# Attention pipeline: value products issued two units behind the scores, four-slot probability buffers, and the attention transpose, output projection and residual add rescheduled on every engine

A Trainium2 kernel in raw Bass, reviewed for correctness before it was run.

## The reference

~~~python
import numpy as np
import jax
import jax.numpy as jnp
def _softmax(x, axis=-1):
    return jax.nn.softmax(x, axis=axis)
def _gelu(x):
    return jax.nn.gelu(x, approximate=True)
def _silu(x):
    return jax.nn.silu(x)
def _sigmoid(x):
    return jax.nn.sigmoid(x)
def _layernorm(x, axis=-1, eps=1e-05):
    m = jnp.mean(x, axis=axis, keepdims=True)
    v = jnp.var(x, axis=axis, keepdims=True)
    return (x - m) / jnp.sqrt(v + eps)
def _scatter_add(tgt, idx, src, axis=0):
    return tgt.at[idx].add(src)
def _segment_sum(src, seg, n):
    return jax.ops.segment_sum(src, seg, n)
kernel_name = 'mk_xattn_ffn_d2_seqx_r8_af16db'
def setup_inputs(seed: int=0):
    np.random.seed(seed)
    _w = jnp.asarray
    def _rec_inputs():
        import jax
        import jax.numpy as jnp
        _rk = jax.random.key(seed)
        x = 7.22e-05 + 1 * jax.random.normal(jax.random.fold_in(_rk, 1), (32, 128, 128), jnp.float32)
        _lenS = 128 - jax.random.randint(jax.random.fold_in(_rk, 7), (32,), 0, max(1, 128 // 4) + 1, jnp.int32)
        _lenS2 = 128 - jax.random.randint(jax.random.fold_in(_rk, 8), (32,), 0, max(1, 128 // 4) + 1, jnp.int32)
        _ctx_1024P = jax.random.normal(jax.random.fold_in(_rk, 11), (32, 16, 128), jnp.float32)
        _ctx_1024c = jax.random.dirichlet(jax.random.fold_in(_rk, 511), 0.3 * jnp.ones((16,), jnp.float32), (32, 128))
        _ctx_1024t = jnp.einsum('bsk,bkd->bsd', _ctx_1024c, _ctx_1024P)
        _ctx_1024t = _ctx_1024t * jax.lax.rsqrt(jnp.mean(jnp.square(_ctx_1024t)) + 1e-12) * 0.953939
        ctx_1024 = 4.13588e-05 + 0.999923 * (_ctx_1024t + 0.3 * jax.random.normal(jax.random.fold_in(_rk, 611), (32, 128, 128), jnp.float32))
        _validS = jnp.arange(128)[None, :] < _lenS[:, None]
        _validS2 = jnp.arange(128)[None, :] < _lenS2[:, None]
        _causal = jnp.tril(jnp.ones((128, 128), dtype=bool))
        mask_BxS2_fk1 = jnp.where(jnp.broadcast_to(_validS2[:, :], (32, 128)), 1.0, 0.0).astype(jnp.float32)
        return (x, ctx_1024, mask_BxS2_fk1)
    x, ctx_1024, mask_BxS2_fk1 = _rec_inputs()
    def _L0_xattn_setup():
        import jax, jax.numpy as jnp
        import numpy as np
        D_MODEL = 128
        NHEAD = 16
        HEAD_DIM = D_MODEL // NHEAD
        key = jax.random.key(seed)
        ks = jax.random.split(key, 11)
        B, S, D = (4, 256, D_MODEL)
        scale = 1.0 / np.sqrt(D)
        inp = {'q': jax.random.normal(ks[0], (B, S, D), jnp.float32), 'k': jax.random.normal(ks[1], (B, S, D), jnp.float32), 'v': jax.random.normal(ks[2], (B, S, D), jnp.float32), 'Wq': jax.random.normal(ks[3], (D, D), jnp.float32) * scale, 'bq': jnp.zeros((D,), jnp.float32), 'Wk': jax.random.normal(ks[4], (D, D), jnp.float32) * scale, 'bk': jnp.zeros((D,), jnp.float32), 'Wv': jax.random.normal(ks[5], (D, D), jnp.float32) * scale, 'bv': jnp.zeros((D,), jnp.float32), 'Wo': jax.random.normal(ks[6], (D, D), jnp.float32) * scale, 'bo': jnp.zeros((D,), jnp.float32)}
        return inp
    _L0_xattn_all = _L0_xattn_setup()
    _L0_xattn_in = {k: v for k, v in _L0_xattn_all.items() if k in ('Wq', 'bq', 'Wk', 'bk', 'Wv', 'bv', 'Wo', 'bo')}
    del _L0_xattn_all
    def _L0_ffn_setup():
        import jax, jax.numpy as jnp
        import numpy as np
        E = 32
        K = 4
        H = 128
        I = 96
        ROUTED_SCALING_FACTOR = 1.0
        key = jax.random.key(seed)
        k0, k1, k2, k3, k4, k5 = jax.random.split(key, 6)
        return {'hidden_states': jax.random.normal(k0, (1, 256, H), jnp.float32), 'gate_w': jax.random.normal(k1, (E, H), jnp.float32) * 0.02, 'w1': jax.random.normal(k2, (E, H, I), jnp.float32) * 0.02, 'w3': jax.random.normal(k3, (E, H, I), jnp.float32) * 0.02, 'w2': jax.random.normal(k4, (E, I, H), jnp.float32) * 0.02, 'e_bias': jax.random.normal(k5, (E,), jnp.float32) * 0.02}
    _L0_ffn_all = _L0_ffn_setup()
    _L0_ffn_in = {k: v for k, v in _L0_ffn_all.items() if k in ('gate_w', 'w1', 'w3', 'w2', 'e_bias')}
    del _L0_ffn_all
    def _L1_xattn_setup():
        import jax, jax.numpy as jnp
        import numpy as np
        B, S, D = (2, 256, 128)
        H, HD = (16, 64)
        key = jax.random.key(seed)
        ks = jax.random.split(key, 10)
        inp = {'queries': jax.random.normal(ks[0], (B, S, D), jnp.float32), 'keys': jax.random.normal(ks[1], (B, S, D), jnp.float32), 'values': jax.random.normal(ks[2], (B, S, D), jnp.float32), 'ind_q': (jax.random.uniform(ks[3], (B, S)) > 0.2).astype(jnp.float32), 'ind_k': (jax.random.uniform(ks[4], (B, S)) > 0.2).astype(jnp.float32), 'ind_v': (jax.random.uniform(ks[5], (B, S)) > 0.2).astype(jnp.float32), 'Wq': jax.random.normal(ks[6], (D, H * HD), jnp.float32) / np.sqrt(D), 'Wk': jax.random.normal(ks[7], (D, H * HD), jnp.float32) / np.sqrt(D), 'Wv': jax.random.normal(ks[8], (D, H * HD), jnp.float32) / np.sqrt(D), 'Wo': jax.random.normal(ks[9], (H * HD, D), jnp.float32) / np.sqrt(H * HD)}
        return inp
    _L1_xattn_all = _L1_xattn_setup()
    _L1_xattn_in = {k: v for k, v in _L1_xattn_all.items() if k in ('Wq', 'Wk', 'Wv', 'Wo')}
    del _L1_xattn_all
    def _L1_ffn_setup():
        import jax, jax.numpy as jnp
        import numpy as np
        B, S, D = (1, 256, 128)
        E, K, H = (8, 2, 64)
        HS = 128
        key = jax.random.key(seed)
        ks = jax.random.split(key, 8)
        sc = lambda fan_in: 1.0 / np.sqrt(fan_in)
        return {'x': jax.random.normal(ks[0], (B, S, D), jnp.float32), 'gate_w': jax.random.normal(ks[1], (D, E), jnp.float32) * sc(D), 'w1': jax.random.normal(ks[2], (E, D, H), jnp.float32) * sc(D), 'w3': jax.random.normal(ks[3], (E, D, H), jnp.float32) * sc(D), 'w2': jax.random.normal(ks[4], (E, H, D), jnp.float32) * sc(H), 'ws1': jax.random.normal(ks[5], (D, HS), jnp.float32) * sc(D), 'ws3': jax.random.normal(ks[6], (D, HS), jnp.float32) * sc(D), 'ws2': jax.random.normal(ks[7], (HS, D), jnp.float32) * sc(HS)}
    _L1_ffn_all = _L1_ffn_setup()
    _L1_ffn_in = {k: v for k, v in _L1_ffn_all.items() if k in ('gate_w', 'w1', 'w3', 'w2', 'ws1', 'ws3', 'ws2')}
    del _L1_ffn_all
    return {'x': x, 'ctx_1024': ctx_1024, 'mask_BxS2_fk1': mask_BxS2_fk1, 'L0_xattn_Wq': _L0_xattn_in['Wq'], 'L0_xattn_bq': _L0_xattn_in['bq'], 'L0_xattn_Wk': _L0_xattn_in['Wk'], 'L0_xattn_bk': _L0_xattn_in['bk'], 'L0_xattn_Wv': _L0_xattn_in['Wv'], 'L0_xattn_bv': _L0_xattn_in['bv'], 'L0_xattn_Wo': _L0_xattn_in['Wo'], 'L0_xattn_bo': _L0_xattn_in['bo'], 'L0_ffn_gate_w': _L0_ffn_in['gate_w'], 'L0_ffn_w1': _L0_ffn_in['w1'], 'L0_ffn_w3': _L0_ffn_in['w3'], 'L0_ffn_w2': _L0_ffn_in['w2'], 'L0_ffn_e_bias': _L0_ffn_in['e_bias'], 'L1_xattn_Wq': _L1_xattn_in['Wq'], 'L1_xattn_Wk': _L1_xattn_in['Wk'], 'L1_xattn_Wv': _L1_xattn_in['Wv'], 'L1_xattn_Wo': _L1_xattn_in['Wo'], 'L1_ffn_gate_w': _L1_ffn_in['gate_w'], 'L1_ffn_w1': _L1_ffn_in['w1'], 'L1_ffn_w3': _L1_ffn_in['w3'], 'L1_ffn_w2': _L1_ffn_in['w2'], 'L1_ffn_ws1': _L1_ffn_in['ws1'], 'L1_ffn_ws3': _L1_ffn_in['ws3'], 'L1_ffn_ws2': _L1_ffn_in['ws2']}
def reference(x, ctx_1024, mask_BxS2_fk1, L0_xattn_Wq, L0_xattn_bq, L0_xattn_Wk, L0_xattn_bk, L0_xattn_Wv, L0_xattn_bv, L0_xattn_Wo, L0_xattn_bo, L0_ffn_gate_w, L0_ffn_w1, L0_ffn_w3, L0_ffn_w2, L0_ffn_e_bias, L1_xattn_Wq, L1_xattn_Wk, L1_xattn_Wv, L1_xattn_Wo, L1_ffn_gate_w, L1_ffn_w1, L1_ffn_w3, L1_ffn_w2, L1_ffn_ws1, L1_ffn_ws3, L1_ffn_ws2):
    import jax
    import jax.numpy as jnp
    def _L0_xattn_ref(q, k, v, Wq, bq, Wk, bk, Wv, bv, Wo, bo):
        import jax, jax.numpy as jnp
        import numpy as np
        D_MODEL = 128
        NHEAD = 16
        HEAD_DIM = D_MODEL // NHEAD
        B, S, D = q.shape
        H, Hd = (NHEAD, HEAD_DIM)
        qh = (q @ Wq.T + bq).reshape(B, S, H, Hd).transpose(0, 2, 1, 3)
        kh = (k @ Wk.T + bk).reshape(B, S, H, Hd).transpose(0, 2, 1, 3)
        vh = (v @ Wv.T + bv).reshape(B, S, H, Hd).transpose(0, 2, 1, 3)
        scores = jnp.einsum('bhqd,bhkd->bhqk', qh, kh) / jnp.sqrt(jnp.float32(Hd))
        attn = jax.nn.softmax(scores, axis=-1)
        out = jnp.einsum('bhqk,bhkd->bhqd', attn, vh)
        out = out.transpose(0, 2, 1, 3).reshape(B, S, D)
        return out @ Wo.T + bo
    def _L0_ffn_ref(hidden_states, gate_w, w1, w3, w2, e_bias):
        import jax, jax.numpy as jnp
        import numpy as np
        E = 32
        K = 4
        H = 128
        I = 96
        ROUTED_SCALING_FACTOR = 1.0
        orig_shape = hidden_states.shape
        x = hidden_states.reshape(-1, orig_shape[-1])
        T = x.shape[0]
        router_logits = x @ gate_w.T
        scores = jax.nn.sigmoid(router_logits.astype(jnp.float32))
        _, topk_ids = jax.lax.top_k(scores + e_bias[None, :], K)
        topk_w = jnp.take_along_axis(scores, topk_ids, axis=1)
        topk_w = topk_w / jnp.sum(topk_w, axis=1, keepdims=True)
        combine = jnp.zeros((T, E), jnp.float32).at[jnp.arange(T)[:, None], topk_ids].add(topk_w)
        g = jnp.einsum('th,ehi->tei', x, w1)
        u = jnp.einsum('th,ehi->tei', x, w3)
        a = jax.nn.silu(g) * u * combine[:, :, None].astype(x.dtype)
        out = jnp.einsum('tei,eih->th', a, w2)
        out = out * ROUTED_SCALING_FACTOR
        return out.reshape(orig_shape)
    def _L1_xattn_ref(queries, keys, values, ind_q, ind_k, ind_v, Wq, Wk, Wv, Wo):
        import jax, jax.numpy as jnp
        import numpy as np
        B, S, D = (2, 256, 128)
        H, HD = (16, 64)
        b, nq, _ = queries.shape
        nk = keys.shape[1]
        Q = (queries @ Wq).reshape(b, nq, H, HD).transpose(0, 2, 1, 3) * ind_q[:, None, :, None]
        K = (keys @ Wk).reshape(b, nk, H, HD).transpose(0, 2, 1, 3) * ind_k[:, None, :, None]
        V = (values @ Wv).reshape(b, nk, H, HD).transpose(0, 2, 1, 3) * ind_v[:, None, :, None]
        scores = jnp.einsum('bhqd,bhkd->bhqk', Q, K) / jnp.sqrt(jnp.float32(HD))
        attn = jax.nn.softmax(scores, axis=-1)
        attn = attn * ind_k[:, None, None, :]
        denom = jnp.sum(attn, axis=-1, keepdims=True)
        attn = attn / jnp.where(denom == 0.0, 1.0, denom)
        out = jnp.einsum('bhqk,bhkd->bhqd', attn, V)
        out = out.transpose(0, 2, 1, 3).reshape(b, nq, H * HD)
        return out @ Wo
    def _L1_ffn_ref(x, gate_w, w1, w3, w2, ws1, ws3, ws2):
        import jax, jax.numpy as jnp
        import numpy as np
        B, S, D = (1, 256, 128)
        E, K, H = (8, 2, 64)
        HS = 128
        b, s, d = x.shape
        xt = x.reshape(-1, d)
        T = xt.shape[0]
        scores = jax.nn.sigmoid(xt @ gate_w)
        top_scores, top_idx = jax.lax.top_k(scores, K)
        top_scores = top_scores / jnp.sum(top_scores, axis=-1, keepdims=True)
        dense = jnp.zeros((T, E), xt.dtype).at[jnp.arange(T)[:, None], top_idx].set(top_scores)
        h = jax.nn.silu(jnp.einsum('td,edh->teh', xt, w1)) * jnp.einsum('td,edh->teh', xt, w3)
        y = jnp.einsum('teh,ehd->ted', h, w2)
        routed = jnp.einsum('ted,te->td', y, dense)
        shared = jax.nn.silu(xt @ ws1) * (xt @ ws3) @ ws2
        return (shared + routed).reshape(b, s, d)
    x = x + _L0_xattn_ref(_layernorm(x, axis=-1), ctx_1024, ctx_1024, L0_xattn_Wq, L0_xattn_bq, L0_xattn_Wk, L0_xattn_bk, L0_xattn_Wv, L0_xattn_bv, L0_xattn_Wo, L0_xattn_bo)
    x = x + _L0_ffn_ref(_layernorm(x, axis=-1), L0_ffn_gate_w, L0_ffn_w1, L0_ffn_w3, L0_ffn_w2, L0_ffn_e_bias)
    x = x + _L1_xattn_ref(_layernorm(x, axis=-1), ctx_1024, ctx_1024, mask_BxS2_fk1, mask_BxS2_fk1, mask_BxS2_fk1, L1_xattn_Wq, L1_xattn_Wk, L1_xattn_Wv, L1_xattn_Wo)
    x = x + _L1_ffn_ref(_layernorm(x, axis=-1), L1_ffn_gate_w, L1_ffn_w1, L1_ffn_w3, L1_ffn_w2, L1_ffn_ws1, L1_ffn_ws3, L1_ffn_ws2)
    return x
_drawn_inputs = setup_inputs
def setup_inputs(seed=0):
    import zlib
    import numpy as np
    out = dict(_drawn_inputs(seed))
    spreads = {'L0_xattn_bq': (0.0, 0.1),
     'L0_xattn_bk': (0.0, 0.8),
     'L0_xattn_bv': (0.0, 0.1),
     'L0_xattn_bo': (0.0, 0.1)}
    factors = {'L0_ffn_gate_w': 6.407,
     'L0_ffn_w1': 5.309,
     'L0_ffn_w3': 5.659,
     'L0_ffn_w2': 5.843,
     'L0_ffn_e_bias': 7.376}
    for name, (base, spread) in spreads.items():
        noise = np.random.default_rng([zlib.crc32(name.encode()), seed]).standard_normal(out[name].shape)
        drawn = base * np.exp(spread * noise) if base else spread * noise
        out[name] = jnp.asarray(drawn.astype(out[name].dtype))
    for name, factor in factors.items():
        out[name] = (out[name] * factor).astype(out[name].dtype)
    return out
~~~

## The kernel before

This version passed the check below.

Parts that the change does not touch are left out, as marked.

~~~python
import concourse.bass as bass
from concourse import mybir
from contextlib import ExitStack
import math
import numpy as np
F32 = mybir.dt.float32
F32R = mybir.dt.float32r
F16 = mybir.dt.float16
ACT = mybir.ActivationFunctionType
ALU = mybir.AluOpType
AX = mybir.AxisListType
B, S, D = 32, 128, 128
P = 128
H = 16
D0, D1 = D // H, 64
GB = 4
G = B // GB
NU = 4
US = GB * NU
LEAD = 5
EPS = 1e-5
E0, I0, K0 = 32, 96, 4
E1, I1, K1, HS = 8, 64, 2, 128
TINY = 1e-37
LIFT = 64.0
LN_LIFT = math.log(LIFT)
NONE = -1e30
class Attn:
    def __init__(self, layer):
        self.layer = layer
        if layer == 0:
            self.rows, self.hd, self.nchunk = 32, D0, 4
        else:
            self.rows, self.hd, self.nchunk = 64, D1, 8
        self.scale = float(np.float32(1.0) / np.sqrt(np.float32(self.hd)))
        self.npart = P // self.rows
        self.natt = H * self.hd // 512 if layer else 1
        qk = [(kind, ch) for ch in range(self.nchunk) for kind in "qk"]
        v = [("v", n) for n in range(GB * H * self.hd // 512)] if layer else [("v", 0)]
        self.fills = [("x", 0), ("c", 0)] + qk + v
        per = len(qk) // 8
        self.slots = {1: [0, 1]}
        for n in range(len(qk)):
            self.slots.setdefault(2 + n // per, []).append(2 + n)
        for n in range(len(v)):
            self.slots.setdefault(10 + n // 2, []).append(2 + len(qk) + n)
        self.qk_done = 2 + len(qk)
    def unit(self, r):
        part = r if self.layer == 0 else r // 2
        first = 0 if self.layer == 0 else 4 * (r % 2)
        return [(first + i, part * self.rows, (first + i) * self.npart + part) for i in range(4)]
def attention(nc, mem, layer, bank, x_all, ctx_all, const, weights):
    c = Attn(layer)
    RW, HD = c.rows, c.hd
    NF = len(c.fills)
    T4 = GB * P
    def sb(name, shape, dt=F32):
        return mem.enter_context(nc.sbuf_tensor(f"{name}_l{layer}", shape, dt))
    def sem(name):
        return mem.enter_context(nc.semaphore(f"{name}_l{layer}"))
    ident = const["ident"]
    xhat = sb("xhat", [P, GB, D])
    ctxm = sb("ctxm", [P, GB, D])
    stats = sb("stats", [P, GB, 6])
    meanvar = sb("meanvar", [P, GB, 2])
    vareps = sb("vareps", [P, GB])
    invdev = sb("invdev", [P, GB])
    rstd = sb("rstd", [P, GB])
    x_hi, x_lo = sb("x_hi", [P, T4], F32R), sb("x_lo", [P, T4], F32R)
    c_hi, c_lo = sb("c_hi", [P, T4], F32R), sb("c_lo", [P, T4], F32R)
    q_a = sb("q_a", [P, 2, c.nchunk, T4], F16)
    k_a = sb("k_a", [P, 2, c.nchunk, T4], F16)
    if layer:
        q_b = sb("q_b", [P, 2, c.nchunk, T4], F16)
        k_b = sb("k_b", [P, 2, c.nchunk, T4], F16)
        mask_g = sb("mask_g", [P, 2, GB])
    else:
        rounded_qk = sb("rounded_qk", [P, 2, T4], F16)
    v_hi = sb("v_hi", [P, 2, GB, H, HD + 1], F16)
    v_lo = sb("v_lo", [P, 2, GB, H, HD + 1], F16)
    negmax = sb("negmax", [P, 2, P])
    negmax_t = sb("negmax_t", [P, 2, P], F16)
    probs = sb("probs", [P, 2, 512])
    p_hi, p_lo = sb("p_hi", [P, 2, 512], F16), sb("p_lo", [P, 2, 512], F16)
    rden = sb("rden", [P, 2, 4])
    den = sb("den", [P, 2, 4])
    att = sb("att", [P, 2, H * HD])
    att_t = sb("att_t", [P, H * HD])
    lift = sb("lift", [P, 1])
    M_BANK, T_BANK, PV_BANK, TR_BANK, PJ_BANK = [0, 1], [2, 3], 4, 5, [6, 7]
    s_stats, s_mv, s_var, s_rstd, s_xhat, s_ctx = (sem(n) for n in ("stats", "mv", "var", "rstd", "xhat", "ctx"))
    s_fill, s_upper, s_lower = sem("fill"), sem("upper"), sem("lower")
    s_max_mm, s_max = sem("max_mm"), sem("max")
    s_nmt_mm, s_nmt = sem("nmt_mm"), sem("nmt")
    s_scores, s_exp, s_exp_hi, s_exp_lo = sem("scores"), sem("exp"), sem("exp_hi"), sem("exp_lo")
    s_pv, s_den, s_rden, s_att = sem("pv"), sem("den"), sem("rden"), sem("att")
    s_att_mm, s_att_t, s_out_mm, s_x = sem("att_mm"), sem("att_t"), sem("out_mm"), sem("x")
    s_set, s_vcol = sem("set"), sem("vcol")
    s_apart = sem("apart")
    def steps(loop, prologue, body, tail):
        prologue()
        body(0, 0, first=True, last=False)
        with loop(0, G // 2 - 1) as pair:
            body(2 * pair + 1, 1, first=False, last=False)
            body(2 * pair + 2, 0, first=False, last=False)
        body(G - 1, 1, first=False, last=True)
        tail()
    def fill_bank(parity, i):
        return bank[PJ_BANK[(parity * NF + i) % 2]]
    def step_tiles(t, g):
        return t[:, bass.ds(g * (GB * D), GB * D)]
    with nc.Block() as block:
        @block.tensor
        def _(pe):
            def fill(g, parity, i):
                kind, n = c.fills[i]
                o = fill_bank(parity, i)
                if kind == "x":
                    pe.wait_ge(s_xhat, g + 1)
                if kind == "c":
                    pe.wait_ge(s_ctx, g + 1)
                if i == 2:
                    pe.wait_ge(s_lower, g * NF + 2)
                elif not (isinstance(g, int) and g == 0 and i < 2):
                    pe.wait_ge(s_lower, g * NF + i - 1)
                if kind in "xc":
                    src = xhat if kind == "x" else ctxm
                    for j in range(GB):
                        last_ = nc.tensor.transpose(o[:, j * P:(j + 1) * P], src[:, j, :], ident[:])
                elif kind in "qk":
                    w_hi, w_lo = weights["w" + kind]
                    m_hi, m_lo = (x_hi, x_lo) if kind == "q" else (c_hi, c_lo)
# ... lines 133 to 135 left out
                    last_ = nc.tensor.matmul(o[:, :], w_lo[:, cols], m_hi[:, :], start=False, stop=True)
                elif layer:
                    w_hi, w_lo = weights["wv"]
                    j, half = divmod(n, 2)
# ... lines 140 to 151 left out
                last_.then_inc(s_fill, 1)
            def maxima(u, g, parity, t, wait):
                j, r = divmod(t, NU)
                if t == 0:
                    pe.wait_ge(s_lower, g * NF + c.qk_done)
                if wait:
                    pe.wait_ge(s_max, u - 1)
                tok = slice(j * P, (j + 1) * P)
# ... lines 160 to 164 left out
                last_.then_inc(s_max_mm, 1)
            def transpose_maxima(b, j, wait):
                pe.wait_ge(s_max, NU * b + NU)
                if wait:
                    pe.wait_ge(s_x, b - 1)
                nc.tensor.transpose(bank[TR_BANK][:, 0:P], negmax[:, j % 2, :], ident[:]).then_inc(s_nmt_mm, 1)
            def scores(u, b, parity, s, wait):
                j, r = divmod(s, NU)
                if r == 0:
                    pe.wait_ge(s_nmt, b + 1)
                if wait:
                    pe.wait_ge(s_exp_hi, u - 1)
                tok = slice(j * P, (j + 1) * P)
                for i, (ch, row, _) in enumerate(c.unit(r)):
                    rows = slice(row, row + RW)
                    o = bank[T_BANK[r % 2]][:, i * P:(i + 1) * P]
                    ka, qa = k_a[rows, parity, ch, tok], q_a[rows, parity, ch, tok]
                    nc.tensor.matmul(o, ka, qa, start=True, stop=False)
                    if layer:
                        nc.tensor.matmul(o, ka, q_b[rows, parity, ch, tok], start=False, stop=False)
                        nc.tensor.matmul(o, k_b[rows, parity, ch, tok], qa, start=False, stop=False)
                    sel = const["sel"][rows, (i if layer == 0 else ch), :]
                    last_ = nc.tensor.matmul(o, sel, negmax_t[rows, j % 2, :], start=False, stop=True)
                last_.then_inc(s_scores, 1)
            def values(u, g, parity, s, wait):
                j, r = divmod(s, NU)
                if s == 0:
                    pe.wait_ge(s_lower, NF * g + NF)
                    if layer:
                        pe.wait_ge(s_vcol, g + 1)
                pe.wait_ge(s_exp_lo, u + 1)
                if wait:
                    pe.wait_ge(s_att, u)
                for i, (_, _, h) in enumerate(c.unit(r)):
                    o = bank[PV_BANK][:, i * (HD + 1):(i + 1) * (HD + 1)]
                    q = slice(i * P, (i + 1) * P)
                    nc.tensor.matmul(o, p_hi[:, r % 2, q], v_hi[:, parity, j, h, :], start=True, stop=False)
                    nc.tensor.matmul(o, p_hi[:, r % 2, q], v_lo[:, parity, j, h, :], start=False, stop=False)
                    last_ = nc.tensor.matmul(o, p_lo[:, r % 2, q], v_hi[:, parity, j, h, :], start=False, stop=True)
                last_.then_inc(s_pv, 1)
            def transpose_att(b, j, n):
                pe.wait_ge(s_att, NU * b + NU)
                if n:
                    pe.wait_ge(s_att_t, b * c.natt + n)
                for m in range(4 if layer else 1):
                    last_ = nc.tensor.transpose(bank[TR_BANK][:, m * P:(m + 1) * P],
                                                att[:, j % 2, (4 * n + m) * P:(4 * n + m + 1) * P], ident[:])
                last_.then_inc(s_att_mm, 1)
            def out(b):
                pe.wait_ge(s_att_t, b * c.natt + c.natt)
                n = H * HD // P
                o = bank[TR_BANK][:, 0:D]
                for m in range(n):
                    last_ = nc.tensor.matmul(o, att_t[:, m * P:(m + 1) * P], weights["wo"][:, m, :],
                                             start=(m == 0), stop=(layer == 1 and m == n - 1))
                if layer == 0:
                    last_ = nc.tensor.matmul(o, const["ones"][:, :], weights["bo"][:, :], start=False, stop=True)
                last_.then_inc(s_out_mm, 1)
            def prologue():
                for i in range(NF):
                    fill(0, 0, i)
                for t in range(LEAD):
                    maxima(t, 0, 0, t, wait=t >= 2)
                transpose_maxima(0, 0, wait=False)
            def body(g, parity, first, last):
                for s in range(US):
                    j, r = divmod(s, NU)
                    b, u = g * GB + j, g * US + s
                    prev = not (first and j == 0)
                    scores(u, b, parity, s, wait=not (first and s < 2))
                    if s:
                        values(u - 1, g, parity, s - 1, wait=not (first and s == 1))
                    elif not first:
                        values(u - 1, g - 1, 1 - parity, US - 1, wait=True)
                    if r == 1 and prev:
                        transpose_att(b - 1, (j - 1) % GB, 0)
                    if not last:
                        for i in c.slots.get(s, []):
                            fill(g + 1, 1 - parity, i)
                    if s + LEAD < US:
                        maxima(u + LEAD, g, parity, s + LEAD, wait=True)
                    elif not last:
                        maxima(u + LEAD, g + 1, 1 - parity, s + LEAD - US, wait=True)
                    if r == 1 and prev and c.natt == 2:
                        transpose_att(b - 1, (j - 1) % GB, 1)
                    if r == 2 and prev:
                        out(b - 1)
                    if r == NU - 1 and not (last and j == GB - 1):
                        transpose_maxima(b + 1, (j + 1) % GB, wait=prev)
            def tail():
                values(B * NU - 1, G - 1, 1, US - 1, wait=True)
                for n in range(c.natt):
                    transpose_att(B - 1, GB - 1, n)
                out(B - 1)
            steps(pe.Fori, prologue, body, tail)
        @block.scalar
        def _(act):
            def fill(g, parity, i):
                kind, n = c.fills[i]
                o = fill_bank(parity, i)
                act.wait_ge(s_fill, g * NF + i + 1)
                if kind in "xc":
                    nc.scalar.activation((x_hi if kind == "x" else c_hi)[:, :], o[:, :],
                                         ACT.Copy).then_inc(s_upper, 1)
                elif kind in "qk" and layer == 0:
                    m = "qk".index(kind)
                    nc.scalar.activation(rounded_qk[:, m, :], o[:, :], ACT.Identity,
                                         scale=const["low"][:, m:m + 1],
                                         bias=weights["low_bias"][:, 4 * m + n:4 * m + n + 1]).then_inc(s_upper, 1)
                elif kind in "qk":
                    nc.scalar.activation((q_a if kind == "q" else k_a)[:, parity, n, :], o[:, :],
                                         ACT.Copy).then_inc(s_upper, 1)
                elif layer:
                    j, half = divmod(n, 2)
                    nh = H // 2
                    nc.scalar.activation(v_hi[:, parity, j, half * nh:(half + 1) * nh, 0:HD],
                                         o[:, :].rearrange("p (h d) -> p h d", d=HD), ACT.Copy,
                                         scale=mask_g[:, parity, j:j + 1]).then_inc(s_upper, 1)
                else:
                    nc.scalar.activation(v_hi[:, parity, :, :, 0:HD].rearrange("p j h d -> p (j h) d"),
                                         o[:, :].rearrange("p (h d) -> p h d", d=HD), ACT.Copy).then_inc(s_upper, 1)
            def transposed_maxima(b, j):
                act.wait_ge(s_nmt_mm, b + 1)
                nc.scalar.activation(negmax_t[:, j % 2, :], bank[TR_BANK][:, 0:P], ACT.Copy).then_inc(s_nmt, 1)
            def exponentials(u, r, wait):
                act.wait_ge(s_scores, u + 1)
                if wait:
                    act.wait_ge(s_pv, u - 1)
                nc.scalar.activation(probs[:, r % 2, :], bank[T_BANK[r % 2]][:, :], ACT.Exp,
                                     scale=c.scale, bias=lift[:, :]).then_inc(s_exp, 1)
                nc.scalar.activation(p_hi[:, r % 2, :], bank[T_BANK[r % 2]][:, :], ACT.Exp,
                                     scale=c.scale, bias=lift[:, :]).then_inc(s_exp_hi, 1)
            def transposed_att(b, n):
                act.wait_ge(s_att_mm, b * c.natt + n + 1)
                width = 512 if layer else P
                nc.scalar.activation(att_t[:, n * 512:n * 512 + width], bank[TR_BANK][:, 0:width],
                                     ACT.Copy).then_inc(s_att_t, 1)
            def prologue():
                act.wait_ge(s_set, 1)
                if layer:
                    act.wait_ge(s_vcol, 1)
                for i in range(NF):
                    fill(0, 0, i)
                transposed_maxima(0, 0)
            def body(g, parity, first, last):
                for s in range(US):
                    j, r = divmod(s, NU)
                    b, u = g * GB + j, g * US + s
                    prev = not (first and j == 0)
                    exponentials(u, r, wait=not (first and s < 2))
                    if r == 1 and prev:
                        transposed_att(b - 1, 0)
                    if not last:
                        if layer and s == 10:
                            act.wait_ge(s_vcol, g + 2)
                            act.sem_inc(s_apart, 1)
                        for i in c.slots.get(s, []):
                            fill(g + 1, 1 - parity, i)
                    if r == 1 and prev and c.natt == 2:
                        transposed_att(b - 1, 1)
                    if r == NU - 1 and not (last and j == GB - 1):
                        transposed_maxima(b + 1, (j + 1) % GB)
            def tail():
                for n in range(c.natt):
                    transposed_att(B - 1, n)
            steps(act.Fori, prologue, body, tail)
        @block.vector
        def _(dve):
            def statistics(g):
                for j in range(GB):
                    last_ = nc.vector.bn_stats(stats[:, j, :], x_all[:, bass.ds((g * GB + j) * D, D)])
                last_.then_inc(s_stats, 1)
                dve.wait_ge(s_stats, g + 1)
                dve.sem_inc(s_apart, 1)
                for j in range(GB):
                    last_ = nc.vector.bn_aggr(meanvar[:, j, :], stats[:, j, :])
                last_.then_inc(s_mv, 1)
            def normalise(g):
                dve.wait_ge(s_rstd, g + 1)
                for j in range(GB):
                    last_ = nc.vector.tensor_scalar(xhat[:, j, :], x_all[:, bass.ds((g * GB + j) * D, D)],
                                                    meanvar[:, j, 0:1], rstd[:, j:j + 1],
                                                    ALU.subtract, ALU.mult)
                last_.then_inc(s_xhat, 1)
            def fill(g, parity, i):
                kind, n = c.fills[i]
                o = fill_bank(parity, i)
                dve.wait_ge(s_upper, g * NF + i + 1)
                if kind in "xc":
                    hi, lo = (x_hi, x_lo) if kind == "x" else (c_hi, c_lo)
                    last_ = nc.vector.tensor_tensor(lo[:, :], o[:, :], hi[:, :].bitcast(F32), ALU.subtract)
                elif kind in "qk" and layer == 0:
                    m = "qk".index(kind)
                    last_ = nc.vector.scalar_tensor_tensor(
                        (q_a if kind == "q" else k_a)[:, parity, n, :], o[:, :],
                        weights["bias"][:, 4 * m + n:4 * m + n + 1], rounded_qk[:, m, :], ALU.add, ALU.subtract)
                elif kind in "qk":
                    hi, lo = (q_a, q_b) if kind == "q" else (k_a, k_b)
                    last_ = nc.vector.tensor_tensor(lo[:, parity, n, :], o[:, :], hi[:, parity, n, :], ALU.subtract)
                elif layer:
                    j, half = divmod(n, 2)
                    heads = slice(half * (H // 2), (half + 1) * (H // 2))
                    last_ = nc.vector.scalar_tensor_tensor(
                        v_lo[:, parity, j, heads, 0:HD], o[:, :].rearrange("p (h d) -> p h d", d=HD),
                        mask_g[:, parity, j:j + 1], v_hi[:, parity, j, heads, 0:HD], ALU.mult, ALU.subtract)
                else:
                    last_ = nc.vector.tensor_tensor(
                        v_lo[:, parity, :, :, 0:HD].rearrange("p j h d -> p (j h) d"),
                        o[:, :].rearrange("p (h d) -> p h d", d=HD),
                        v_hi[:, parity, :, :, 0:HD].rearrange("p j h d -> p (j h) d"), ALU.subtract)
                last_.then_inc(s_lower, 1)
            def maxima(u, t):
                j, r = divmod(t, NU)
                dve.wait_ge(s_max_mm, u + 1)
                m0 = c.unit(r)[0][1] + (0 if layer == 0 else c.unit(r)[0][0])
                nc.vector.tensor_reduce(negmax[:, j % 2, m0:m0 + 4],
                                        bank[M_BANK[t % 2]][:, :].rearrange("p (a b) -> p a b", b=P),
                                        AX.X, ALU.max, negate=True).then_inc(s_max, 1)
            def attention_out(u, j, r):
                dve.wait_ge(s_pv, u + 1)
                o = bank[PV_BANK][:, 0:4 * (HD + 1)].rearrange("p (a b) -> p a b", b=HD + 1)
                nc.vector.tensor_scalar(den[:, r % 2, :], o[:, :, HD], TINY, None, ALU.max).then_inc(s_den, 1)
                dve.wait_ge(s_den, u + 1)
                nc.vector.reciprocal(rden[:, r % 2, :], den[:, r % 2, :]).then_inc(s_rden, 1)
                dve.wait_ge(s_rden, u + 1)
                h0 = c.unit(r)[0][2]
                dst = att[:, j % 2, :].rearrange("p (c n d) -> p c n d", n=c.npart, d=HD)
                dst = dst[:, h0 // c.npart:h0 // c.npart + 4, h0 % c.npart, :]
                nc.vector.tensor_tensor(dst, o[:, :, 0:HD],
                                        rden[:, r % 2, :].unsqueeze(2).broadcast_to([P, 4, HD]),
                                        ALU.mult).then_inc(s_att, 1)
            def add(b):
                dve.wait_ge(s_out_mm, b + 1)
                x_b = x_all[:, bass.ds(b * D, D)]
                nc.vector.tensor_tensor(x_b, bank[TR_BANK][:, 0:D], x_b, ALU.add).then_inc(s_x, 1)
            def prologue():
                nc.vector.memset(negmax[:, :, :], 0.0)
                nc.vector.memset(v_lo[:, :, :, :, HD], 0.0)
                if layer == 0:
                    nc.vector.memset(v_hi[:, :, :, :, HD], 1.0)
                nc.vector.memset(lift[:, :], LN_LIFT).then_inc(s_set, 1)
                dve.wait_ge(s_set, 1)
                statistics(0)
                normalise(0)
                for i in range(NF):
                    fill(0, 0, i)
                for t in range(LEAD):
                    maxima(t, t)
            def body(g, parity, first, last):
                for s in range(US):
                    j, r = divmod(s, NU)
                    b, u = g * GB + j, g * US + s
                    prev = not (first and j == 0)
                    if s == 0 and not last:
                        statistics(g + 1)
                    if s:
                        attention_out(u - 1, (s - 1) // NU, (s - 1) % NU)
                    elif not first:
                        attention_out(u - 1, GB - 1, NU - 1)
                    if not last:
                        for i in c.slots.get(s, []):
                            fill(g + 1, 1 - parity, i)
                    if not (last and s + LEAD >= US):
                        maxima(u + LEAD, (s + LEAD) % US)
                    if s == 0 and not last:
                        normalise(g + 1)
                    if r == 2 and prev:
                        add(b - 1)
            def tail():
                attention_out(B * NU - 1, GB - 1, NU - 1)
                add(B - 1)
            steps(dve.Fori, prologue, body, tail)
        @block.gpsimd
        def _(pool):
            def deviation(g):
                pool.wait_ge(s_mv, g + 1)
                nc.gpsimd.tensor_tensor(vareps[:, :], meanvar[:, :, 1], const["eps"][:, :].broadcast_to([P, GB]),
                                        ALU.add).then_inc(s_var, 1)
                pool.wait_ge(s_var, (2 if layer else 1) * g + 1)
                nc.gpsimd.tensor_tensor((invdev if layer else rstd)[:, :], vareps[:, :],
                                        const["power"][:, :].broadcast_to([P, GB]),
                                        ALU.pow).then_inc(s_var if layer else s_rstd, 1)
                if layer:
                    pool.wait_ge(s_var, 2 * g + 2)
                    pool.sem_inc(s_apart, 1)
                    nc.gpsimd.tensor_tensor(rstd[:, :], invdev[:, :], const["mask"][:, bass.ds(g * GB, GB)],
                                            ALU.mult).then_inc(s_rstd, 1)
            def context(g, parity, wait, values=False):
                if wait:
                    pool.wait_ge(s_fill, (g - 1) * NF + 2)
                    pool.sem_inc(s_apart, 1)
                if layer == 0:
                    nc.gpsimd.tensor_copy(ctxm[:, :, :].rearrange("p j d -> p (j d)"),
                                          step_tiles(ctx_all, g)).then_inc(s_ctx, 1)
                    return
                columns = const["mask"][:, bass.ds(g * GB, GB)]
                nc.gpsimd.tensor_tensor(ctxm[:, :, :], step_tiles(ctx_all, g).rearrange("p (j d) -> p j d", d=D),
                                        columns.unsqueeze(2).broadcast_to([P, GB, D]),
                                        ALU.mult).then_inc(s_ctx, 1)
                if values:
                    pool.wait_ge(s_pv, US * (g - 1))
                    pool.sem_inc(s_apart, 1)
                nc.gpsimd.tensor_copy(mask_g[:, parity, :], columns)
                nc.gpsimd.tensor_copy(v_hi[:, parity, :, :, HD],
                                      columns.unsqueeze(2).broadcast_to([P, GB, H])).then_inc(s_vcol, 1)
            def lower_probs(u, r):
                pool.wait_ge(s_exp_hi, u + 1)
                nc.gpsimd.tensor_tensor(p_lo[:, r % 2, :], probs[:, r % 2, :], p_hi[:, r % 2, :],
                                        ALU.subtract).then_inc(s_exp_lo, 1)
            def prologue():
                context(0, 0, wait=False)
                deviation(0)
            def body(g, parity, first, last):
                for s in range(US):
                    if s == 0 and not last:
                        deviation(g + 1)
                    lower_probs(g * US + s, s % NU)
                    if s == 0 and not last:
                        context(g + 1, 1 - parity, wait=True, values=not first)
            steps(pool.Fori, prologue, body, lambda: None)
def load_and_split(nc, mem, pairs, plain):
    widest = max(hi.shape[1] for _, hi, _ in pairs)
    stage = [mem.enter_context(nc.sbuf_tensor(f"stage_{nc.next_id()}", [P, widest], F32)) for _ in range(2)]
    s_in = [mem.enter_context(nc.semaphore(f"staged_{nc.next_id()}")) for _ in pairs]
    s_plain = mem.enter_context(nc.semaphore(f"plain_{nc.next_id()}"))
    s_hi = mem.enter_context(nc.semaphore(f"split_upper_{nc.next_id()}"))
    s_lo = mem.enter_context(nc.semaphore(f"split_lower_{nc.next_id()}"))
    with nc.Block() as block:
        @block.sync
        def _(sp):
            for n, (src, hi, _) in enumerate(pairs):
                if n >= 2:
                    sp.wait_ge(s_lo, n - 1)
                sp.dma_start(shaped(stage[n % 2][:, 0:hi.shape[1]], src), src).then_inc(s_in[n], 16)
            for src, dst in plain:
                sp.dma_start(dst, src).then_inc(s_plain, 16)
            sp.wait_ge(s_plain, 16 * len(plain))
        @block.scalar
        def _(act):
            for n, (_, hi, _) in enumerate(pairs):
                act.wait_ge(s_in[n], 16)
                nc.scalar.activation(hi, stage[n % 2][:, 0:hi.shape[1]], ACT.Copy).then_inc(s_hi, 1)
        @block.vector
# ... lines 508 to 516 left out
def layer0_weights(nc, mem, bank, const, d, w, raw):
    s_raw, s_mm, s_hi, s_lo, s_lb = (mem.enter_context(nc.semaphore(n)) for n in
# ... lines 519 to 562 left out
def ffn(nc, mem, layer, bank, x_all, const, w, out):
# ... lines 564 to 567 left out
    T = B * S
    def sb(name, shape, dt=F32):
        return mem.enter_context(nc.sbuf_tensor(f"{name}_f{layer}", shape, dt))
    def sem(name):
        return mem.enter_context(nc.semaphore(f"{name}_f{layer}"))
# ... lines 573 to 598 left out
    LB = bank[6], bank[7]
    with nc.Block() as block:
# ... lines 601 to 633 left out
        def _(dve):
# ... lines 635 to 643 left out
            for g in range(G):
# ... lines 645 to 656 left out
                nc.vector.tensor_tensor(x_lo[:, g * 512:(g + 1) * 512], bank[g % 2][:, :],
                                        x_hi[:, g * 512:(g + 1) * 512].bitcast(F32), ALU.subtract).then_inc(s_low, 1)
        @block.gpsimd
        def _(pool):
            for g in range(G):
                pool.wait_ge(s_mv, g + 1)
                nc.gpsimd.tensor_scalar(vareps[:, g % 2, :], meanvar[:, g % 2, :, 1], EPS, None,
                                        ALU.add).then_inc(s_var, 1)
                pool.wait_ge(s_var, g + 1)
                nc.gpsimd.tensor_tensor(rstd[:, g % 2, :], vareps[:, g % 2, :],
                                        const["power"][:, :].broadcast_to([P, nt]), ALU.pow).then_inc(s_rstd, 1)
    s_c, s_ct, s_cu = sem("choice"), sem("comb_tr"), sem("comb_up")
    s_comb = sem("comb")
    with nc.Block() as block:
        @block.vector
        def _(dve):
# ... lines 673 to 679 left out
            if layer == 0:
                after(nc.vector.tensor_tensor(biased[:, :, 0:ne], score[:, :, :],
                                              w["ebias"][:, :].unsqueeze(1).broadcast_to([P, B, ne]), ALU.add))
            else:
                after(nc.vector.tensor_copy(biased[:, :, 0:ne], score[:, :, :]))
# ... lines 685 to 693 left out
            after(nc.vector.tensor_tensor(score[:, :, :], comb[:, :, 0:ne], score[:, :, :], ALU.mult))
            after(nc.vector.tensor_reduce(total[:, :], score[:, :, :], AX.X, ALU.add))
            after(nc.vector.reciprocal(total[:, :], total[:, :]))
            for h in range(2):
# ... lines 698 to 727 left out
    GATE, UP, CB, YB, TB = [bank[0], bank[1]], [bank[2], bank[3]], [bank[4], bank[5]], bank[6], bank[7]
    with nc.Block() as block:
# ... lines 730 to 800 left out
        def _(dve):
            def add(g):
                dve.wait_ge(s_ytr, g + 1)
                nc.vector.tensor_tensor(tiles(x_all, g), TB[:, :], tiles(x_all, g), ALU.add).then_inc(s_x, 1)
            def body(g, parity, first):
                for k in range(nc_):
# ... lines 807 to 817 left out
                    if k == 3 and not first:
                        add(g - 1)
            steps(dve.Fori, body)
            add(G - 1)
        if out is not None:
            @block.sync
# ... lines 824 to 829 left out
def program(nc, a, out):
    with ExitStack() as mem:
        def sb(name, shape, dt=F32):
            return mem.enter_context(nc.sbuf_tensor(name, shape, dt))
        bank = [mem.enter_context(nc.psum_tensor(f"bank{i}", [P, 512], F32)) for i in range(8)]
# ... lines 835 to 842 left out
        s_in, s_mk = (mem.enter_context(nc.semaphore(n)) for n in ("inputs", "mask_tr"))
        const["s_power"] = mem.enter_context(nc.semaphore("power_set"))
        def rounded(name, shape, dram, scope):
            t = scope.enter_context(nc.sbuf_tensor(name, shape, F16))
            raw_ = scope.enter_context(nc.sbuf_tensor(name + "_raw", shape, F32))
            s1, s2 = (scope.enter_context(nc.semaphore(f"{name}_{i}")) for i in range(2))
# ... lines 849 to 879 left out
        with ExitStack() as scope:
            def sc(name, shape, dt=F32):
                return scope.enter_context(nc.sbuf_tensor(name, shape, dt))
# ... lines 883 to 899 left out
        with ExitStack() as scope:
            def sc(name, shape, dt=F32):
                return scope.enter_context(nc.sbuf_tensor(name, shape, dt))
# ... lines 903 to 906 left out
            with ExitStack() as staging:
                const["pick0"] = scope.enter_context(nc.sbuf_tensor("pick0", [64, n0 // P, P], F32R))
# ... lines 909 to 915 left out
        with ExitStack() as scope:
            def sc(name, shape, dt=F32):
                return scope.enter_context(nc.sbuf_tensor(name, shape, dt))
            w = {n: (sc(f"{n}1_hi", [P, H * D1], F32R), sc(f"{n}1_lo", [P, H * D1], F32R)) for n in ("wq", "wk", "wv")}
            w["wo"] = sc("wo1", [P, H * D1 // P, D])
            const["sel"] = scope.enter_context(nc.sbuf_tensor("sel1", [P, 8, P], F16))
# ... lines 922 to 928 left out
        with ExitStack() as scope:
            def sc(name, shape, dt=F32):
                return scope.enter_context(nc.sbuf_tensor(name, shape, dt))
# ... lines 932 to 936 left out
            const["pick1"] = scope.enter_context(nc.sbuf_tensor("pick1", [32, n1 // P, P], F32R))
# ... lines 938 to 950 left out
def load_and_split_plain(nc, mem, plain):
    s = mem.enter_context(nc.semaphore(f"plain_in_{nc.next_id()}"))
# ... lines 953 to 958 left out
def round_constant(nc, mem, t, name, dram):
    raw = mem.enter_context(nc.sbuf_tensor(name + "_raw", list(t.shape), F32))
    s = mem.enter_context(nc.semaphore(name + "_in"))
# ... lines 962 to 1000 left out
def kernel(**inputs):
# ... lines 1002 to 1006 left out
    args = {n: nc.dram_tensor(n, v.shape, F32, kind="ExternalInput").ap() for n, v in arrays.items()}
    out = nc.dram_tensor("out", (B, S, D), F32, kind="ExternalOutput").ap()
# ... lines 1009 to 1012 left out
~~~

## The change

The change lengthens the software pipeline of both attention layers so that the tensor engine multiplies probabilities by values for unit u-2 instead of u-1. This gives ScalarE and GpSimd a full extra unit to produce `p_hi` and `p_lo`. The probability buffers grow from two slots to four, indexed directly by `r`, so ScalarE may run further ahead of the value products. The transpose of the finished batch moves to `r == 2`. The output projection and its residual add move to `r == 3`, ahead of that step's fills, so that they follow the later completion of each batch.

~~~diff
--- before.py
+++ after.py
@@ -17,8 +17,9 @@
 G = B // GB
 NU = 4
 US = GB * NU
 LEAD = 5
+LAG = 2
 EPS = 1e-5
 E0, I0, K0 = 32, 96, 4
 E1, I1, K1, HS = 8, 64, 2, 128
 TINY = 1e-37
@@ -79,10 +80,10 @@
     v_hi = sb("v_hi", [P, 2, GB, H, HD + 1], F16)
     v_lo = sb("v_lo", [P, 2, GB, H, HD + 1], F16)
     negmax = sb("negmax", [P, 2, P])
     negmax_t = sb("negmax_t", [P, 2, P], F16)
-    probs = sb("probs", [P, 2, 512])
-    p_hi, p_lo = sb("p_hi", [P, 2, 512], F16), sb("p_lo", [P, 2, 512], F16)
+    probs = sb("probs", [P, NU, 512])
+    p_hi, p_lo = sb("p_hi", [P, NU, 512], F16), sb("p_lo", [P, NU, 512], F16)
     rden = sb("rden", [P, 2, 4])
     den = sb("den", [P, 2, 4])
     att = sb("att", [P, 2, H * HD])
     att_t = sb("att_t", [P, H * HD])
@@ -197,11 +198,11 @@
                     pe.wait_ge(s_att, u)
                 for i, (_, _, h) in enumerate(c.unit(r)):
                     o = bank[PV_BANK][:, i * (HD + 1):(i + 1) * (HD + 1)]
                     q = slice(i * P, (i + 1) * P)
-                    nc.tensor.matmul(o, p_hi[:, r % 2, q], v_hi[:, parity, j, h, :], start=True, stop=False)
-                    nc.tensor.matmul(o, p_hi[:, r % 2, q], v_lo[:, parity, j, h, :], start=False, stop=False)
-                    last_ = nc.tensor.matmul(o, p_lo[:, r % 2, q], v_hi[:, parity, j, h, :], start=False, stop=True)
+                    nc.tensor.matmul(o, p_hi[:, r, q], v_hi[:, parity, j, h, :], start=True, stop=False)
+                    nc.tensor.matmul(o, p_hi[:, r, q], v_lo[:, parity, j, h, :], start=False, stop=False)
+                    last_ = nc.tensor.matmul(o, p_lo[:, r, q], v_hi[:, parity, j, h, :], start=False, stop=True)
                 last_.then_inc(s_pv, 1)
             def transpose_att(b, j, n):
                 pe.wait_ge(s_att, NU * b + NU)
                 if n:
@@ -231,29 +232,30 @@
                     j, r = divmod(s, NU)
                     b, u = g * GB + j, g * US + s
                     prev = not (first and j == 0)
                     scores(u, b, parity, s, wait=not (first and s < 2))
-                    if s:
-                        values(u - 1, g, parity, s - 1, wait=not (first and s == 1))
+                    if s >= LAG:
+                        values(u - LAG, g, parity, s - LAG, wait=not (first and s == LAG))
                     elif not first:
-                        values(u - 1, g - 1, 1 - parity, US - 1, wait=True)
-                    if r == 1 and prev:
+                        values(u - LAG, g - 1, 1 - parity, US + s - LAG, wait=True)
+                    if r == 2 and prev:
                         transpose_att(b - 1, (j - 1) % GB, 0)
+                    if r == 3 and prev:
+                        out(b - 1)
                     if not last:
                         for i in c.slots.get(s, []):
                             fill(g + 1, 1 - parity, i)
                     if s + LEAD < US:
                         maxima(u + LEAD, g, parity, s + LEAD, wait=True)
                     elif not last:
                         maxima(u + LEAD, g + 1, 1 - parity, s + LEAD - US, wait=True)
-                    if r == 1 and prev and c.natt == 2:
+                    if r == 2 and prev and c.natt == 2:
                         transpose_att(b - 1, (j - 1) % GB, 1)
-                    if r == 2 and prev:
-                        out(b - 1)
                     if r == NU - 1 and not (last and j == GB - 1):
                         transpose_maxima(b + 1, (j + 1) % GB, wait=prev)
             def tail():
-                values(B * NU - 1, G - 1, 1, US - 1, wait=True)
+                for n in range(LAG, 0, -1):
+                    values(B * NU - n, G - 1, 1, US - n, wait=True)
                 for n in range(c.natt):
                     transpose_att(B - 1, GB - 1, n)
                 out(B - 1)
             steps(pe.Fori, prologue, body, tail)
@@ -288,12 +290,12 @@
                 nc.scalar.activation(negmax_t[:, j % 2, :], bank[TR_BANK][:, 0:P], ACT.Copy).then_inc(s_nmt, 1)
             def exponentials(u, r, wait):
                 act.wait_ge(s_scores, u + 1)
                 if wait:
-                    act.wait_ge(s_pv, u - 1)
-                nc.scalar.activation(probs[:, r % 2, :], bank[T_BANK[r % 2]][:, :], ACT.Exp,
+                    act.wait_ge(s_pv, u - NU + 1)
+                nc.scalar.activation(probs[:, r, :], bank[T_BANK[r % 2]][:, :], ACT.Exp,
                                      scale=c.scale, bias=lift[:, :]).then_inc(s_exp, 1)
-                nc.scalar.activation(p_hi[:, r % 2, :], bank[T_BANK[r % 2]][:, :], ACT.Exp,
+                nc.scalar.activation(p_hi[:, r, :], bank[T_BANK[r % 2]][:, :], ACT.Exp,
                                      scale=c.scale, bias=lift[:, :]).then_inc(s_exp_hi, 1)
             def transposed_att(b, n):
                 act.wait_ge(s_att_mm, b * c.natt + n + 1)
                 width = 512 if layer else P
@@ -310,18 +312,18 @@
                 for s in range(US):
                     j, r = divmod(s, NU)
                     b, u = g * GB + j, g * US + s
                     prev = not (first and j == 0)
-                    exponentials(u, r, wait=not (first and s < 2))
-                    if r == 1 and prev:
+                    exponentials(u, r, wait=not (first and s < NU))
+                    if r == 2 and prev:
                         transposed_att(b - 1, 0)
                     if not last:
                         if layer and s == 10:
                             act.wait_ge(s_vcol, g + 2)
                             act.sem_inc(s_apart, 1)
                         for i in c.slots.get(s, []):
                             fill(g + 1, 1 - parity, i)
-                    if r == 1 and prev and c.natt == 2:
+                    if r == 2 and prev and c.natt == 2:
                         transposed_att(b - 1, 1)
                     if r == NU - 1 and not (last and j == GB - 1):
                         transposed_maxima(b + 1, (j + 1) % GB)
             def tail():
@@ -416,23 +418,23 @@
                     b, u = g * GB + j, g * US + s
                     prev = not (first and j == 0)
                     if s == 0 and not last:
                         statistics(g + 1)
-                    if s:
-                        attention_out(u - 1, (s - 1) // NU, (s - 1) % NU)
-                    elif not first:
-                        attention_out(u - 1, GB - 1, NU - 1)
+                    if not (first and s < LAG):
+                        t = (s - LAG) % US
+                        attention_out(u - LAG, t // NU, t % NU)
+                    if r == 3 and prev:
+                        add(b - 1)
                     if not last:
                         for i in c.slots.get(s, []):
                             fill(g + 1, 1 - parity, i)
                     if not (last and s + LEAD >= US):
                         maxima(u + LEAD, (s + LEAD) % US)
                     if s == 0 and not last:
                         normalise(g + 1)
-                    if r == 2 and prev:
-                        add(b - 1)
             def tail():
-                attention_out(B * NU - 1, GB - 1, NU - 1)
+                for n in range(LAG, 0, -1):
+                    attention_out(B * NU - n, GB - 1, NU - n)
                 add(B - 1)
             steps(dve.Fori, prologue, body, tail)
         @block.gpsimd
         def _(pool):
@@ -468,9 +470,9 @@
                 nc.gpsimd.tensor_copy(v_hi[:, parity, :, :, HD],
                                       columns.unsqueeze(2).broadcast_to([P, GB, H])).then_inc(s_vcol, 1)
             def lower_probs(u, r):
                 pool.wait_ge(s_exp_hi, u + 1)
-                nc.gpsimd.tensor_tensor(p_lo[:, r % 2, :], probs[:, r % 2, :], p_hi[:, r % 2, :],
+                nc.gpsimd.tensor_tensor(p_lo[:, r, :], probs[:, r, :], p_hi[:, r, :],
                                         ALU.subtract).then_inc(s_exp_lo, 1)
             def prologue():
                 context(0, 0, wait=False)
                 deviation(0)
~~~

## The check

The check is the build for the chip, then a run in the instruction-level simulator with its race detector on. The run must end, and the outputs must be finite and agree with the reference within bounds. The ways it can end:

A. it passes
B. a data race: two accesses to the same memory (SBUF, PSUM or DRAM) that nothing orders, a PSUM bank conflict among them
C. a semaphore race: a wait that different increments can meet, or an increment or clear that is not ordered with a wait and can change what the wait sees
D. deadlock or hang: instructions wait on each other for ever, whether the build finds the cycle, the simulator stops, or the run times out
E. NaN or inf turns up in an output or on the way
F. wrong values: finite, but they differ from the reference by more than the check allows
G. a read of memory that was never written or still holds another tile's data, or an access out of bounds
H. the build refuses the kernel: no space, an operand or instruction that the hardware rules do not allow, or a check of the builder such as low-precision accumulation
I. the chip stops the program with an error

## The review, before the run

**Probability slots (`probs`, `p_hi`, `p_lo`).** Unit u uses slot r = u mod 4, so the slot's previous owner is u-4. ScalarE now waits `s_pv >= u - NU + 1 = u-3`, which means values 0..u-4 are complete. `values(u-4)` itself waited `s_exp_lo >= u-3`, so GpSimd has also finished reading `probs` and writing `p_lo` for that unit. GpSimd's new `p_lo` write follows `s_exp_hi >= u+1`, hence the same wait. Only the first four units skip the wait. All three engines index by `r`. Safe.

**Score banks 2 and 3.** They still use `r % 2`, and `scores` waits `s_exp_hi >= u-1`, so unit u-2 has been read twice. Safe.

**Bank 4.** `values(uu)` waits `s_att >= uu`. Only unit 0 skips, at `first and s == LAG`. `attention_out(u-2)` waits `s_pv >= u-1`. At s = 0 and 1 of a later body, PE uses step indices 14 and 15 of the old parity, and DVE uses t = 14 and 15. The tails cover units 510 and 511 with r = 2 and 3. Total: 512 increments on each side.

**Bank 5 (maxima transpose, attention transpose, projection).**
- `transpose_att(b-1, 0)` at r = 2 follows `scores` at r = 0, which waited `s_nmt >= b+1`, so ScalarE has read the maxima.
- `out(b-1)` waits for all `s_att_t` of that batch.
- `transpose_maxima(b+1)` closes r = 3 and waits `s_x >= b`, so `add(b-1)` has read the bank.
- In the tail there is no `s_x` wait. `transpose_att(B-1, 0)` waits `s_att >= 512`, and `add(B-2)` precedes `attention_out(510)` and `(511)` on VectorE. Safe.

**`att` and `att_t`.** `transpose_att(b-1)` needs `s_att >= 4b`. Unit 4b-1 leaves VectorE at its step 4b+1, one step before PE needs it. Batch b+2 first overwrites the slot after `values(4b+8)`, which PE issues after both transposes of batch b. `att_t` is rewritten only after PE transposes that come after `out`.

**Values across bodies.** Old-parity `v_hi` and `v_lo` are now read until s = 1 of the next body. Fills overwrite them only from s = 10, behind `s_fill`. GpSimd's mask column waits `s_pv >= US * (g - 1)`, called with g+1, so it needs all 16g values.

**Deadlock at that GpSimd wait (layer 1).** GpSimd stops at s = 0 until PE issues `values(16g-1)` at s = 1.
- That product needs `s_exp_lo >= 16g`, already delivered in the previous body.
- It also needs `s_att >= 16g-1`, which VectorE supplies first thing at s = 0.
- VectorE's `normalise(g+1)` needs `deviation(g+1)`, which GpSimd runs before blocking.
- `s_ctx` is also raised before the block, so the context fill at s = 1 proceeds.

No cycle.

**Deadlock within a step.** At r = 2, PE runs transpose 0, fills, maxima, transpose 1, and ScalarE consumes the transposes and fills in that order. At r = 3, PE runs `out`, fills, maxima, `transpose_maxima`, and VectorE runs `add`, fills, maxima. `transpose_maxima(b+1)` needs `s_max >= 4b+8`, reached at VectorE step 4b+2. At s = 10 the new `transposed_att` precedes the `s_vcol` wait and depends only on work PE has already issued.

**SBUF, the place deserving least trust.** The change adds 4 + 2 + 2 = 8 KiB per partition. Layer 1 then needs about 138 KiB for attention tiles (64 for q/k, 32.5 for v, 16 for probabilities, 12 for `att` and `att_t`). Weights with `sel1` add 30 KiB, and `x_all` with `ctx_all` 32 KiB. That is about 200 KiB plus small constants.

The Trainium skill's SBUF page gives about 208 KiB usable, so it fits if the 8 KiB of `stage_*` and 4 KiB of raw `sel` are released before `attention`. The lines calling these helpers are not shown; the layer 0 FFN uses a separate `staging` stack, which suggests release.

**Numerics.** The same products run with the same start flags and rounding; only order and slots change.

Chances: A 0.86, B 0.03, C 0.01, D 0.03, E 0.005, F 0.01, G 0.01, H 0.04, I 0.005.

Forecast: A.

## The result

The version passed the check.

## Which parts matter

Each of these was run through the same check:

- the change without its part at lines 201 to 241 (from `nc.tensor.matmul(o, p_hi[:, r % 2, q], v_hi[:, parity, j, h, :], start`) of the kernel before: deadlocked ("DeadlockException: Deadlock detected! / simulate(): machine quiescent with 28 timeline(s) still parked — deadlock: /   core 0 I-2643: parked on SemWait { wait: SyncWait { sync_type: semaphore, id: 122, ant_name: Some("nmt_mm_l0"), wait_mode: sem_ge_imm, wait_value: Some(3), wait_reg: None }, receive_overhead_ns: 8 }")
- the change without its part at lines 292 to 315 (from `act.wait_ge(s_pv, u - 1)`) of the kernel before: read memory that it had not written, or went out of bounds ("RuntimeError: Attempt to read data for sbuf tensor probs_l0 (id: 57) accessed memory that's uninitialized")

## Why

**Probability slots.** `probs`, `p_hi` and `p_lo` have four slots, and unit u uses slot r = u mod 4, last used by unit u-4. `act.wait_ge(s_pv, u - NU + 1)` demands u-3 increments, so value products 0 to u-4 are complete. Those products had waited for `s_exp_lo`, so GpSimd had also finished with that slot. A bound one smaller would leave product u-4 out of this wait. The tensor engine also issues that product two steps before `scores(u)`, whose semaphore ScalarE waits on as well, so what such a bound would do is not shown (not run).

The index must change on three engines together. The second run shows this for ScalarE. It keeps `r % 2` on ScalarE, so slots 2 and 3 of `probs` and `p_hi` are never written. The first read that can miss is GpSimd's, at unit 2: `lower_probs` passes `s_exp_hi >= 3` and reads `probs[:, 2, :]`. The tool reports `probs_l0` as uninitialised. The semaphore counts are met; only the address is wrong.

**Transpose bank and projection.** At r = 3 of batch b the tensor engine issues `out(b - 1)`, then fills, then maxima, then `transpose_maxima(b + 1, ...)`. The last waits `s_x >= b`, which only `add(b - 1)` supplies. That add waits `s_out_mm >= b`, supplied by `out(b - 1)`. The holder is therefore earlier in the same queue than the waiter, and no cycle forms along this chain.

The first run bears on this, though it also puts back `r % 2`, the lag of one and the transpose at r = 1 on the tensor engine. Its range holds the inserted `out(b - 1)` at r = 3, while the deletion of the old call at r = 2 lies below the range. As read from the ranges, no projection is left in the loop, only the one in the tail. Count it in the first body, batch 1, step 7:
- The tensor engine issues its fill and maxima, then stops in `transpose_maxima(2, ...)` on `s_x >= 1`.
- VectorE has issued `attention_out(5)` and stops in `add(0)` on `s_out_mm >= 1`.
- ScalarE stops in `transposed_maxima(2, ...)` on `s_nmt_mm >= 3`.

The printed park is on `nmt_mm_l0` with value 3, which agrees. Placing `out` after `transpose_maxima` within r = 3 would close the same loop (not run).

**The lag across bodies and in the tails.** At s = 0 and 1 the tensor engine takes steps 14 and 15 of the previous group with the opposite parity. VectorE computes the same steps through `t = (s - LAG) % US`. `B * NU` is 128. Both tails take units 126 and 127, so `s_pv` and `s_att` each reach 128. A tail left at one unit would leave `s_att` short of the 128 that the last `transpose_att` waits for (not run).

**GpSimd's wait in layer 1.** `context(g + 1, ...)` waits for 16g value products, and product 16g-1 is now issued at s = 1. Its inputs come from the previous body and from VectorE at s = 0. Before it blocks, GpSimd has already issued `deviation(g + 1)` and raised `s_ctx`.

**Space.** The extra 8 KiB per partition is accepted by the build.

**Not settled.** No run removes the VectorE, GpSimd or buffer-size parts alone. Nothing shown measures whether the longer lag saves time.

## On a chip

By the skill's PSUM page, two engines on one bank and quadrant at the same time raise an error on a chip; here the code orders the reuse of bank 5 by `s_nmt`, `s_att_t` and `s_x`, and in the tail by `s_att`, and the simulator's race detector found nothing. No run on a chip is shown, so errors and timing there are open.

## The review in hindsight

The forecast was right. Two steps decided it. The first was the slot count, "values 0..u-4 are complete", together with the remark that all three engines index by `r`. The second was the order at r = 3, "`out`, fills, maxima, `transpose_maxima`". The two runs with parts left out fail in these two areas.

The review did not say why the order at r = 3 matters: `transpose_maxima` reaches its own queue's `out` through `s_x`, `add` and `s_out_mm`. Spelling that chain out would have turned a listing into an argument.

There are two small slips. VectorE does not supply `s_att` "first thing at s = 0". `statistics(g + 1)` comes before `attention_out` there. It waits only on VectorE's own `s_stats`, so the conclusion stands. The review also counts 512 units with 510 and 511 in the tails; `B * NU` is 128, so the tail units are 126 and 127 and the last `transpose_att` waits `s_att >= 128`. The argument is the same with the right numbers.

The least trust went to SBUF space, which rested partly on lines left out; the build accepted it.

## What to carry to other kernels

When a buffer gains slots, check that every engine's index changes with it: an engine left on the old index can satisfy every semaphore and still leave slots unwritten. When an instruction is moved within a step, follow each later wait in the same queue through the other engines, and confirm that it does not lead back to an instruction that now comes after it or is gone. When a pipeline's lag grows, recount the first body's skipped steps and every engine's tail.
